# A change to a kernel

A Trainium2 kernel in raw Bass. Each change is traced through the code before it is run; then its result is given, and at the end why.

## The inputs

From the reference program:

~~~python
kernel_name = 'mk_decoder_postln_d1_seqx_r4_e032c2'
~~~

The reference program's inputs, by name, type and shape:

~~~text
x: float32 [4, 1024, 256]
ctx_1024: float32 [4, 154, 256]
L0_attn_Wq: float32 [256, 256]
L0_attn_Wk: float32 [256, 256]
L0_attn_Wv: float32 [256, 256]
L0_attn_Wo: float32 [256, 256]
L0_xattn_Wq: float32 [16, 256, 16]
L0_xattn_bq: float32 [16, 16]
L0_xattn_Wk: float32 [16, 256, 16]
L0_xattn_bk: float32 [16, 16]
L0_xattn_Wv: float32 [16, 256, 16]
L0_xattn_bv: float32 [16, 16]
L0_xattn_Wo: float32 [256, 256]
L0_xattn_bo: float32 [256]
L0_ffn_w_gate: float32 [704, 256]
L0_ffn_w_up: float32 [704, 256]
L0_ffn_w_down: float32 [256, 704]
~~~

## The kernel

This version passes the check below. Parts that the changes do not touch are left out, as marked.

~~~python
import concourse.bass as bass
from concourse import mybir
from contextlib import ExitStack
FP32 = mybir.dt.float32
BF16 = mybir.dt.bfloat16
U32 = mybir.dt.uint32
ALU = mybir.AluOpType
ACT = mybir.ActivationFunctionType
X = mybir.AxisListType.X
BATCH, SEQ, HID = 4, 1024, 256
HEADS, HD = 16, 16
CTX = 154
FF = 704
WINDOW = 256
P = 128
CHUNK = 512
NCHUNK = SEQ // CHUNK
TILES = CHUNK // P
KT = HID // P
PAIRS = HEADS // 2
GROUPS = HEADS // 4
ROWS = 100
NEG = -1.0e30
EPS = 1e-5
MAGIC = 2.0 ** 22
CTXP = 160
CTX2 = CTX - P
# ... lines 28 to 32 left out
NT = BATCH * SEQ // P
ROW_LAG = 2
FILL, STEADY, DRAIN = range(3)
class Signal:
    def __init__(self, sem, per, unit=1):
        self.sem, self.per, self.unit = sem, per, unit
    def value(self, it, k):
        return it * (self.per * self.unit) + (k * self.unit + 1)
def pass_slots(rows, with_probs, with_rows):
    lag = ROW_LAG if with_probs else 0
    slots = []
    for slot in range(PAIRS + 2 if with_probs else PAIRS):
        r = slot - lag
# ... lines 46 to 51 stand in the diff
        def sb(name, shape, dt=FP32):
            return ctx.enter_context(nc.sbuf_tensor(name, shape, dt))
        def pb(name, shape, dt=FP32):
            return ctx.enter_context(nc.psum_tensor(name, shape, dt))
        owned = {"sync": [], "tensor": [], "scalar": [], "vector": [], "gpsimd": []}
        def sig(engine, name, per, unit=1):
            sem = ctx.enter_context(nc.semaphore(name))
            owned[engine].append(sem)
            return Signal(sem, per, unit)
        def scratch(name, shape, dt):
            return nc.dram_tensor(name, shape, dt, kind="Internal").ap()
        x1_d = scratch("x1_d", (BATCH * NCHUNK, CHUNK, HID), FP32)
        x2_d = scratch("x2_d", (BATCH * NCHUNK, CHUNK, HID), FP32)
        q_d = [scratch(f"q_d{c}", (2, HID, CHUNK), BF16) for c in range(NCHUNK)]
        k_d = scratch("k_d", (2, HID, WINDOW), BF16)
        kx_d = scratch("kx_d", (2, HID, CTX), BF16)
        ident = sb("ident", [P, P])
        identb = sb("identb", [P, P], BF16)
        mask_f = sb("mask_f", [P, 2, P])
        mask_q = sb("mask_q", [P, 4, P], BF16)
# ... lines 72 to 75 left out
        ones3 = sb("ones3", [3, CHUNK], BF16)
        minus1 = sb("minus1", [P, 1])
        nmean_f = [sb(f"nmean_f{i}", [P, 1]) for i in range(2)]
        pow_c = sb("pow_c", [P, TILES])
# ... lines 80 to 82 left out
        area_f = sb("area_f", [P, 24 * CHUNK])
        area_b = sb("area_b", [P, NCHUNK * PAIRS * CHUNK], BF16)
# ... lines 85 to 102 left out
        xtok = [carve(TILES, HID) for c in range(NCHUNK)]
        probs = [carve(3, CHUNK) for i in range(4)]
        o_tok = [carve(TILES, GROUPS, 4, HD) for c in range(NCHUNK)]
        res = [carve(TILES, HID) for c in range(NCHUNK)]
        carve = carver(area_b)
        q_rows = [carve(PAIRS, CHUNK) for c in range(NCHUNK)]
# ... lines 109 to 116 left out
        k_lo = sb("k_lo", [P, KT, WINDOW], BF16)
# ... lines 118 to 121 left out
        v_sb = sb("v_sb", [P, 2, HEADS, 32])
# ... lines 123 to 126 left out
        nm_hi = [sb(f"nm_hi{c}", [HEADS, CHUNK], BF16) for c in range(NCHUNK)]
        nm_lo = [sb(f"nm_lo{c}", [HEADS, CHUNK], BF16) for c in range(NCHUNK)]
        oT_raw = [sb(f"oT_raw{i}", [P, CHUNK]) for i in range(2)]
        rsum = [sb(f"rsum{i}", [P, TILES, 4, 1]) for i in range(2)]
        o_hi = sb("o_hi", [P, KT, CHUNK], BF16)
        o_lo = sb("o_lo", [P, KT, CHUNK], BF16)
        stats = sb("stats", [P, TILES, 6])
        meanvar = sb("meanvar", [P, TILES, 2])
        carry = sb("carry", [P, 1])
        var_eps = sb("var_eps", [P, TILES])
        rstd = sb("rstd", [P, TILES])
        psum = pb("psum", [P, 8, CHUNK])
        ps_t, ps_r, ps_o, ps_m = psum[:, 0:3, :], psum[:, 3:5, :], psum[:, 5, :], psum[:, 6:8, :]
# ... lines 140 to 177 left out
        w_hi_made = ctx.enter_context(nc.semaphore("w_hi_made"))
        prep_dve = ctx.enter_context(nc.semaphore("prep_dve"))
        prep_pool = ctx.enter_context(nc.semaphore("prep_pool"))
# ... lines 181 to 187 stand in the diff
                self.k_out = sig("sync", f"{ph}_k_out", 2, 16)
                self.km_in = sig("sync", f"{ph}_km_in", 6, 16)
                self.kp_in = sig("sync", f"{ph}_kp_in", 6, 16)
# ... lines 191 to 200 left out
                self.row_ps = sig("tensor", f"{ph}_row_ps", rows * n)
                self.nm_ps = sig("tensor", f"{ph}_nm_ps", n)
                self.t_ps = sig("tensor", f"{ph}_t_ps", PAIRS * n)
                self.o_ps = sig("tensor", f"{ph}_o_ps", GROUPS * n)
                self.ot_ps = sig("tensor", f"{ph}_ot_ps", GROUPS * n)
                self.of_ps = sig("tensor", f"{ph}_of_ps", KT * n)
                self.y_ps = sig("tensor", f"{ph}_y_ps", TILES * n)
# ... lines 208 to 211 left out
                self.v_sb = sig("scalar", f"{ph}_v_sb", 2)
                self.nm_hi = sig("scalar", f"{ph}_nm_hi", n)
                self.probs = sig("scalar", f"{ph}_probs", PAIRS * n)
                self.o_raw = sig("scalar", f"{ph}_o_raw", GROUPS * n)
                self.o_hi = sig("scalar", f"{ph}_o_hi", KT * n)
# ... lines 217 to 219 left out
                self.k_lo = sig("vector", f"{ph}_k_lo", 2)
                self.row_max = sig("vector", f"{ph}_row_max", rows * n)
                self.nm_lo = sig("vector", f"{ph}_nm_lo", n)
                self.o_rsum = sig("vector", f"{ph}_o_rsum", GROUPS * n)
                self.o_tok = sig("vector", f"{ph}_o_tok", GROUPS * n)
                self.o_lo = sig("vector", f"{ph}_o_lo", KT * n)
                self.res = sig("vector", f"{ph}_res", TILES * n)
                self.stat = sig("vector", f"{ph}_stat", TILES * n)
                self.aggr = sig("vector", f"{ph}_aggr", n)
                self.var = sig("vector", f"{ph}_var", n)
                self.y = sig("vector", f"{ph}_y", n)
                self.rstd = sig("gpsimd", f"{ph}_rstd", n)
        class FfnSignals:
            def __init__(self):
# ... lines 234 to 240 left out
                self.y_ps = sig("tensor", "ff_y_ps", 1)
# ... lines 242 to 264 left out
        SA, CA, F = AttentionSignals("sa", False), AttentionSignals("ca", True), FfnSignals()
# ... lines 266 to 293 left out
        def _(sp):
# ... lines 295 to 308 left out
            def attention(s, it, cross, x_d, y_d, before, stage):
                km, kp = (kx_rows_m, kx_rows_p) if cross else (k_rows_m, k_rows_p)
# ... lines 311 to 325 left out
                def load_residual(c):
                    sp.wait_ge(s.y_out[c].sem, s.y_out[c].value(it, 0))
                    if before is not None:
                        sp.wait_ge(before.y_out[c].sem, before.y_out[c].value(BATCH - 1, 1))
                    sp.dma_start(res[c][:, :, :], chunk_of(x_d, c)).then_inc(s.r_in[c].sem, 16)
# ... lines 331 to 348 left out
                def move_k(b):
                    sp.wait_ge(s.k_hi.sem, s.k_hi.value(it, 2 * b + 2))
                    sp.wait_ge(s.k_lo.sem, s.k_lo.value(it, 2 * b + 2))
# ... lines 352 to 356 left out
                def move_v(b):
                    sp.wait_ge(s.v_sb.sem, s.v_sb.value(it, 2 * b + 2))
# ... lines 359 to 363 left out
                def move_max(c):
                    b = c % 2
                    sp.wait_ge(s.nm_hi.sem, s.nm_hi.value(it, c + 1))
                    sp.wait_ge(s.nm_lo.sem, s.nm_lo.value(it, c + 1))
                    for j in range(2):
                        for part, src in enumerate((nm_hi[b], nm_lo[b])):
                            row = 96 + 2 * j + part
                            sp.dma_start(
                                q_rows[b][row:row + 1, :, :],
                                src[PAIRS * j:PAIRS * j + PAIRS, :]).then_inc(s.nm_in[b].sem, 16)
                def store(c):
                    sp.wait_ge(s.y.sem, s.y.value(it, c + 1))
                    sp.dma_start(chunk_of(y_d, c), res[c][:, :, :]).then_inc(s.y_out[c].sem, 16)
# ... lines 377 to 387 left out
                for c in range(NCHUNK):
# ... lines 389 to 393 left out
                    if stage == STEADY:
                        if c == 1:
                            sp.wait_ge(s.t_ps.sem, s.t_ps.value(it, NCHUNK * PAIRS))
# ... lines 397 to 400 left out
                        elif cross:
# ... lines 402 to 404 left out
            attention(SA, 0, False, t["x"], x1_d, None, FILL)
            with sp.Fori(0, BATCH - 1) as it:
                attention(SA, it, False, t["x"], x1_d, None, STEADY)
            attention(SA, BATCH - 1, False, t["x"], x1_d, None, DRAIN)
            attention(CA, 0, True, x1_d, x2_d, SA, FILL)
            with sp.Fori(0, BATCH - 1) as it:
                attention(CA, it, True, x1_d, x2_d, SA, STEADY)
            attention(CA, BATCH - 1, True, x1_d, x2_d, SA, DRAIN)
            for c in range(NCHUNK):
                sp.wait_ge(CA.y_out[c].sem, CA.y_out[c].value(BATCH - 1, 1))
            def slot(n, par, has, half):
# ... lines 416 to 435 left out
        def _(pe):
# ... lines 437 to 444 left out
            def attention(s, it, cross, stage):
                wq, wk, wv, wo = (CQ, CK, CV, CO) if cross else (SQ, SK, SV, SO)
                nkeys = CTX if cross else WINDOW
                km, kp = (kx_rows_m, kx_rows_p) if cross else (k_rows_m, k_rows_p)
                def weight(slot, k, lo, hi):
                    return (w_hi[:, slot, k, lo:hi], w_lo[:, slot, k, lo:hi])
# ... lines 451 to 465 stand in the diff
                    last.then_inc(s.xt_ps.sem, 1)
                def project_q(c):
                    pe.wait_ge(s.x_hi.sem, s.x_hi.value(it, c + 1))
                    pe.wait_ge(s.x_lo.sem, s.x_lo.value(it, c + 1))
                    for m in range(KT):
                        last = split_matmul(ps_m[:, m, :],
                                            [weight(wq, k, m * P, (m + 1) * P) for k in range(KT)],
                                            [(xT_hi[c % 2][:, k, :], xT_lo[c % 2][:, k, :]) for k in range(KT)],
                                            True, not cross)
                        if cross:
                            last = nc.tensor.matmul(ps_m[:, m, :], bias3[:, BQ, m * P:(m + 1) * P],
                                                    ones3[:, :], start=False, stop=True)
                        last.then_inc(s.q_ps.sem, 1)
                src_hi, src_lo = (cT_hi, cT_lo) if cross else (xT_hi[0], xT_lo[0])
                def project_k(c):
                    if cross:
                        pe.wait_ge(s.ctx_hi.sem, s.ctx_hi.value(it, c // 2 + 1))
                        pe.wait_ge(s.ctx_lo.sem, s.ctx_lo.value(it, c // 2 + 1))
                    for m in range(KT):
                        pe.wait_ge(s.q_lo.sem, s.q_lo.value(it, 2 * c + m + 1))
                        out = ps_m[:, m, 0:nkeys]
                        last = split_matmul(out, [weight(wk, k, m * P, (m + 1) * P) for k in range(KT)],
                                            [(src_hi[:, k, 0:nkeys], src_lo[:, k, 0:nkeys]) for k in range(KT)],
                                            True, not cross)
                        if cross:
                            last = nc.tensor.matmul(out, bias3[:, BK, m * P:(m + 1) * P],
                                                    ones3[:, 0:nkeys], start=False, stop=True)
                        last.then_inc(s.k_ps.sem, 1)
                def project_v(c):
                    for m in range(2):
                        pe.wait_ge(s.q_lo.sem, s.q_lo.value(it, 2 * c + m + 1))
                        a, b = m * P, min((m + 1) * P, nkeys)
                        out = ps_m[0:b - a, m, 0:HID]
                        last = split_matmul(out, [(src_hi[:, k, a:b], src_lo[:, k, a:b]) for k in range(KT)],
                                            [weight(wv, k, 0, HID) for k in range(KT)], True, not cross)
                        if cross:
# ... lines 502 to 554 stand in the diff
                    if g == 0:
# ... lines 556 to 561 stand in the diff
                        if cross:
                            last = nc.tensor.matmul(ps_t[:, j, :], kp[0:ROWS, g, j, 0:P], q, start=True, stop=True)
                        else:
                            nc.tensor.matmul(ps_t[:, j, :], kp[0:ROWS, g, j, 0:P], q, start=True, stop=False)
                            nc.tensor.matmul(ps_t[:, j, :].rearrange("p (w n) -> p w n", w=2)[:, :, 0:P],
                                             identb[:, :], mask_k[:, 0:2, :], start=False, stop=True)
                    if cross:
                        if g % 2:
                            for h in range(4):
                                gg, j = g - 1 + h // 2, h % 2
                                last = nc.tensor.matmul(ps_t[32 * h:32 * h + 32, 2, :],
                                                        kp[0:ROWS, gg, j, P:CTXP], q_rows[c][0:ROWS, gg, :],
                                                        start=True, stop=True)
                    else:
                        late = q.rearrange("p (w n) -> p w n", w=2)[:, :, P:2 * P]
                        for j in range(2):
                            nc.tensor.matmul(ps_t[:, 2, 256 * j:256 * j + 256].rearrange("p (w n) -> p w n", w=2),
                                             kp[0:ROWS, g, j, P:2 * P], late, start=j == 0, stop=False,
                                             skip_group_check=True)
                        last = nc.tensor.matmul(ps_t[:, 2, :].rearrange("p (w n) -> p w n", n=P), identb[:, :],
                                                mask_k[:, :, :], start=False, stop=True, skip_group_check=True)
                    last.then_inc(s.t_ps.sem, 1)
# ... lines 584 to 589 stand in the diff
                    for h in range(4):
                        v = vx_sb[:, 4 * grp + h, :] if cross else v_sb[:, 0, 4 * grp + h, :]
                        nc.tensor.matmul(ps_o[32 * h:32 * h + 32, :], v, pr[h // 2][:, h % 2, :],
                                         start=True, stop=False, skip_group_check=True)
                    if cross:
                        last = nc.tensor.matmul(ps_o[:, :], vx_blk[:, grp, :], pr[1][:, 2, :],
                                                start=False, stop=True, skip_group_check=True)
                    else:
                        for h in range(4):
                            late = ps_o[32 * h:32 * h + 32, :].rearrange("p (w n) -> p w n", w=2)[:, :, P:2 * P]
                            half = pr[h // 2][:, 2, 256 * (h % 2):256 * (h % 2) + 256]
                            last = nc.tensor.matmul(late, v_sb[:, 1, 4 * grp + h, :],
                                                    half.rearrange("p (w n) -> p w n", w=2),
                                                    start=False, stop=True, skip_group_check=True)
                    last.then_inc(s.o_ps.sem, 1)
                def transpose_out(c, grp):
# ... lines 606 to 631 stand in the diff
                    for tt in range(TILES):
# ... lines 633 to 641 stand in the diff
                        if cross:
                            last = nc.tensor.matmul(out, ones3[:, 0:P], bias3[:, BO, :], start=False, stop=True)
                        last.then_inc(s.y_ps.sem, 1)
                def passes(c_probs, c_rows):
                    for g, units in pass_slots(s.rows, c_probs is not None, c_rows is not None):
                        if g is not None and g < PAIRS:
                            scores(c_probs, g)
                        for n in units:
                            score_rows(c_rows, n)
                        if g is not None and g >= 2 and g % 2 == 0:
                            weigh_values(c_probs, g // 2 - 1)
# ... lines 653 to 662 stand in the diff
                    passes(c, c + 1 if more else None)
# ... lines 664 to 672 stand in the diff
                attention(SA, it, False, STEADY)
            attention(SA, BATCH - 1, False, DRAIN)
            attention(CA, 0, True, FILL)
            with pe.Fori(0, BATCH - 1) as it:
                attention(CA, it, True, STEADY)
            attention(CA, BATCH - 1, True, DRAIN)
            pe.wait_ge(wq_pool, 3 * 3)
            pe.wait_ge(CA.res.sem, CA.res.value(BATCH - 1, TILES * NCHUNK))
            pe_fills = 0
            for i in range(2):
                for k in range(KT):
                    region = psum[:, 4 * (pe_fills % 2):4 * (pe_fills % 2) + 2, :].rearrange("p b n -> p (b n)")
                    if pe_fills >= 2:
# ... lines 686 to 703 left out
            def slot(n, par, has, half):
# ... lines 705 to 713 left out
                if has(0):
                    pe.wait_ge(F.fx_hi.sem, F.fx_hi.value(n, 1))
                    pe.wait_ge(F.fx_lo.sem, F.fx_lo.value(n, 1))
                    for i, (bank, used, done) in enumerate(((ps_g, F.silu, F.g_ps), (ps_u, F.h, F.u_ps))):
                        if has(-1):
                            pe.wait_ge(used.sem, used.value(n - 1, 1))
                        for half_ in range(2):
                            cols = slice(half_ * HALF, (half_ + 1) * HALF)
                            last = split_matmul(bank[:, half_, 0:HALF],
# ... lines 723 to 734 left out
                if has(-3):
# ... lines 736 to 740 left out
                    split_matmul(ps_y[:, 0:HID], [(hT_hi[0:r, a, :], hT_lo[0:r, a, :]) for a, r in tiles],
                                 [(wdT[0][0:r, a, :], wdT[1][0:r, a, :]) for a, r in tiles],
                                 True, True).then_inc(F.y_ps.sem, 1)
            ffn_slots(pe, slot)
        @block.scalar
        def _(act):
            start_at_one(act, "scalar")
            act.wait_ge(w_loaded, 16)
            nc.scalar.copy(w_hi[:, :, :, :], w_f[:, :, :, :]).then_inc(w_hi_made, 1)
            def attention(s, it, cross, stage):
                def hi_x(c):
                    act.wait_ge(s.xt_ps.sem, s.xt_ps.value(it, c + 1))
                    nc.scalar.copy(xT_hi[c % 2][:, :, :], ps_m[:, :, :]).then_inc(s.x_hi.sem, 1)
                def hi_ctx(c):
                    act.wait_ge(s.ctx_in.sem, s.ctx_in.value(it, c // 2 + 1))
                    nc.scalar.copy(cT_hi[:, :, :], cT_f[:, :, :]).then_inc(s.ctx_hi.sem, 1)
                def hi_q(c):
                    for m in range(KT):
                        act.wait_ge(s.q_ps.sem, s.q_ps.value(it, 2 * c + m + 1))
                        nc.scalar.mul(q_hi[c % 2][:, m, :], ps_m[:, m, :], 0.25).then_inc(s.q_hi.sem, 1)
                def hi_k(c):
                    nkeys = CTX if cross else WINDOW
                    for m in range(KT):
                        act.wait_ge(s.k_ps.sem, s.k_ps.value(it, 2 * (c // 2) + m + 1))
                        nc.scalar.copy(k_hi[:, m, 0:nkeys], ps_m[:, m, 0:nkeys]).then_inc(s.k_hi.sem, 1)
                def values(c):
                    for m in range(2):
                        act.wait_ge(s.v_ps.sem, s.v_ps.value(it, 2 * (c // 2) + m + 1))
                        heads = ps_m[:, m, 0:HID].rearrange("p (h r) -> p h r", r=HD)
                        if not cross:
                            nc.scalar.copy(v_sb[:, m, :, 0:HD], heads).then_inc(s.v_sb.sem, 1)
                        elif m == 0:
                            nc.scalar.copy(vx_sb[:, :, 0:HD], heads).then_inc(s.v_sb.sem, 1)
                        else:
# ... lines 775 to 790 stand in the diff
                    banks = 3 if not cross or g % 2 else 2
                    nc.scalar.activation(probs[g % 4][:, 0:banks, :], ps_t[:, 0:banks, :],
                                         ACT.Exp).then_inc(s.probs.sem, 1)
                def raw_out(c, grp):
                    act.wait_ge(s.o_ps.sem, s.o_ps.value(it, c * GROUPS + grp + 1))
                    act.wait_ge(s.ot_ps.sem, s.ot_ps.value(it, max(0, c * GROUPS + grp - 1)))
                    nc.scalar.copy(oT_raw[grp % 2][:, :], ps_o[:, :]).then_inc(s.o_raw.sem, 1)
                def hi_heads(c):
                    for k in range(KT):
# ... lines 800 to 806 stand in the diff
                            exps(c_probs, g)
# ... lines 808 to 824 stand in the diff
                attention(SA, it, False, STEADY)
            attention(SA, BATCH - 1, False, DRAIN)
            attention(CA, 0, True, FILL)
            with act.Fori(0, BATCH - 1) as it:
                attention(CA, it, True, STEADY)
            attention(CA, BATCH - 1, True, DRAIN)
            for f, (hi, _, bank) in enumerate(weight_fills()):
                act.wait_ge(wt_ps, f + 1)
                nc.scalar.copy(hi, bank).then_inc(wt_hi, 1)
            def slot(n, par, has, half):
                if has(-3):
                    act.wait_ge(F.ht_ps.sem, F.ht_ps.value(n - 3, 1))
                    nc.scalar.copy(hT_hi[:, :, :], ps_h[:, 0:FFT * P].rearrange("p (a n) -> p a n", n=P)
# ... lines 838 to 844 left out
                if has(-4):
                    act.wait_ge(F.rstd.sem, F.rstd.value(n - 4, 1))
                    act.wait_ge(F.shift.sem, F.shift.value(n - 4, 1))
                    if has(-6):
                        act.wait_ge(F.y_out[par].sem, F.y_out[par].value(half(-6), 1))
# ... lines 850 to 857 left out
                if has(1):
                    act.wait_ge(F.xt_ps.sem, F.xt_ps.value(n + 1, 1))
                    nc.scalar.copy(fT_hi[1 - par][:, :, :], ps_x[:, 0:HID].rearrange("p (k n) -> p k n", k=KT)
# ... lines 861 to 863 left out
        def _(dve):
# ... lines 865 to 874 left out
            nc.vector.tensor_copy(identb[:, :], ident[:, :])
            nc.vector.tensor_copy(mask_q[:, :, :], mask_f[:, 0:1, :].to_broadcast([P, 4, P]))
            nc.vector.tensor_copy(mask_k[:, :, :], mask_f[:, 1:2, :].to_broadcast([P, 4, P]))
            dve.wait_ge(prep_pool, 1)
            for g in range(PAIRS):
                nc.vector.tensor_copy(k_rows_p[96:ROWS, g, :, :], sel_f[96:ROWS, :, :])
                nc.vector.tensor_copy(kx_rows_p[96:ROWS, g, :, 0:CTX], sel_f[96:ROWS, :, 0:CTX])
# ... lines 882 to 886 left out
            for part in (1, 0):
                out = bias3 if part == 0 else bias_r
                link(nc.vector.scalar_tensor_tensor(out[:, :, :], bias_p[:, part], bias_e[:, part:part + 1],
                                                    bias_r[:, :, :], ALU.mult, ALU.add))
# ... lines 891 to 898 left out
            for i, w in enumerate((wg_f[0], wg_f[1], wd_f)):
# ... lines 900 to 908 left out
                flat = w[:, :, :].rearrange("p a k -> p (a k)")
                link(nc.vector.tensor_scalar(magic.bitcast(U32), flat.bitcast(U32), 0x7F800000, 0x00400000,
                                             ALU.bitwise_and, ALU.bitwise_or))
                nc.vector.tensor_scalar(magic, magic, 1.5, MAGIC, ALU.max, ALU.mult).then_inc(wq_steps, 1)
            def attention(s, it, cross, stage):
                def lo_x(c):
                    dve.wait_ge(s.x_hi.sem, s.x_hi.value(it, c + 1))
                    nc.vector.tensor_tensor(xT_lo[c % 2][:, :, :], ps_m[:, :, :], xT_hi[c % 2][:, :, :],
                                                             ALU.subtract).then_inc(s.x_lo.sem, 1)
                def lo_q(c):
                    for m in range(KT):
                        dve.wait_ge(s.q_hi.sem, s.q_hi.value(it, 2 * c + m + 1))
                        nc.vector.scalar_tensor_tensor(
                            q_lo[c % 2][:, m, :], ps_m[:, m, :], 0.25, q_hi[c % 2][:, m, :], ALU.mult, ALU.subtract).then_inc(s.q_lo.sem, 1)
                def lo_k(c):
                    nkeys = CTX if cross else WINDOW
                    for m in range(KT):
                        dve.wait_ge(s.k_hi.sem, s.k_hi.value(it, 2 * (c // 2) + m + 1))
                        nc.vector.tensor_tensor(
# ... lines 928 to 946 stand in the diff
                    heads = ps_m[:, grp % 2, :].rearrange("p (t h r) -> p t h r", t=TILES, h=4)
                    nc.vector.reciprocal(rsum[grp % 2][:, :, :, :], heads[:, :, :, HD:HD + 1]).then_inc(s.o_rsum.sem, 1)
                    dve.wait_ge(s.o_rsum.sem, s.o_rsum.value(it, c * GROUPS + grp + 1))
                    nc.vector.tensor_tensor(
                        o_tok[c][:, :, grp, :, :], heads[:, :, :, 0:HD],
                        rsum[grp % 2][:, :, :, :].to_broadcast([P, TILES, 4, HD]), ALU.mult).then_inc(s.o_tok.sem, 1)
# ... lines 953 to 965 stand in the diff
                        nc.vector.bn_stats(stats[:, tt, :], res[c][:, tt, :]).then_inc(s.stat.sem, 1)
                    dve.wait_ge(s.stat.sem, s.stat.value(it, (c + 1) * TILES))
                    nc.vector.memset(carry[:, :], 0.0)
                    for tt in range(TILES):
                        last = nc.vector.bn_aggr(meanvar[:, tt, :], stats[:, tt, :])
                    last.then_inc(s.aggr.sem, 1)
                    dve.wait_ge(s.aggr.sem, s.aggr.value(it, c + 1))
                    nc.vector.tensor_scalar(var_eps[:, :], meanvar[:, :, 1], EPS, None, ALU.add).then_inc(s.var.sem, 1)
                    dve.wait_ge(s.rstd.sem, s.rstd.value(it, c + 1))
                    for tt in range(TILES):
                        last = nc.vector.tensor_scalar(res[c][:, tt, :], res[c][:, tt, :], meanvar[:, tt, 0:1],
                                                       rstd[:, tt:tt + 1], ALU.subtract, ALU.mult)
                    last.then_inc(s.y.sem, 1)
                def passes(c_probs, c_rows):
                    for g, units in pass_slots(s.rows, c_probs is not None, c_rows is not None):
# ... lines 981 to 983 left out
                            normalise(c_probs, (g - 3) // 2)
                def lo_ctx(c):
# ... lines 986 to 1003 stand in the diff
                    passes(c, c + 1 if more else None)
# ... lines 1005 to 1012 stand in the diff
                attention(SA, it, False, STEADY)
            attention(SA, BATCH - 1, False, DRAIN)
            attention(CA, 0, True, FILL)
            with dve.Fori(0, BATCH - 1) as it:
                attention(CA, it, True, STEADY)
            attention(CA, BATCH - 1, True, DRAIN)
            for f, (hi, lo, bank) in enumerate(weight_fills()):
                dve.wait_ge(wt_hi, f + 1)
                nc.vector.tensor_tensor(lo, bank, hi, ALU.subtract).then_inc(wt_lo, 1)
# ... lines 1022 to 1034 left out
            def add_magic(n, absolute, steps, total, norm, magic, summed):
# ... lines 1036 to 1038 left out
                nc.vector.tensor_tensor(summed[:, :], norm[:, :], magic[:, :], ALU.add).then_inc(total.sem, 1)
            def slot(n, par, has, half):
# ... lines 1041 to 1050 left out
                if has(2):
                    dve.wait_ge(F.xf_in[par].sem, F.xf_in[par].value(half(2), 1))
# ... lines 1053 to 1069 left out
                if has(-3):
                    dve.wait_ge(F.y_ps.sem, F.y_ps.value(n - 3, 1))
                    dve.wait_ge(F.xr_in[1 - par].sem, F.xr_in[1 - par].value(half(-3), 1))
# ... lines 1073 to 1086 left out
        def _(pool):
# ... lines 1088 to 1110 left out
            for i, w in enumerate((wg_f[0], wg_f[1], wd_f)):
                pool.wait_ge(wq_steps, i + 1)
                blocks = w[:, :, :].rearrange("p a (b n) -> p (a b) n", n=BLK)
                flat = w[:, :, :].rearrange("p a k -> p (a k)")
# ... lines 1115 to 1152 left out
def kernel(x, ctx_1024, L0_attn_Wq, L0_attn_Wk, L0_attn_Wv, L0_attn_Wo, L0_xattn_Wq, L0_xattn_bq, L0_xattn_Wk,
# ... lines 1154 to 1158 left out
    def rows(w):
# ... lines 1160 to 1191 left out
~~~

## The check

Each version is built for the chip and then run in the instruction-level simulator with its race detector on. The run must end, and the outputs must be finite and agree with the reference within bounds. A version can fail by a data race, a semaphore race, a deadlock, NaN or inf, wrong values, a read of memory that it has not written, or a refusal by the build. The simulator fills memory that was never written with NaN and refuses most reads of bytes that still belong to an earlier tile.

## Change 1, to the kernel above

~~~diff
--- before.py
+++ after.py
@@ -46,6 +46,11 @@
         units = range(r * rows // PAIRS, (r + 1) * rows // PAIRS) if with_rows and 0 <= r < PAIRS else range(0)
         slots.append((slot if with_probs else None, units))
     return slots
+def row_unit(n, cross):
+    if cross:
+        return n // PAIRS, n % PAIRS, 1
+    window, r = n // 12, n % 12
+    return (2 * window, 2 * r, 2) if r < 4 else (2 * window + 1, r - 4, 1)
 def build_program(nc, t):
     ctx = ExitStack()
     with ctx, nc.allow_non_contiguous_dma(reason="small strided weight loads"):
@@ -181,7 +186,7 @@
         prepared = ctx.enter_context(nc.semaphore("prepared"))
         class AttentionSignals:
             def __init__(self, ph, cross):
-                n, rows = NCHUNK, 16 if cross else 12
+                n, rows = NCHUNK, 32 if cross else 24
                 self.rows = rows
                 self.x_in = [sig("sync", f"{ph}_x_in{c}", 1, 16) for c in range(n)]
                 self.ctx_in = sig("sync", f"{ph}_ctx_in", 1 if cross else 0, 16)
@@ -451,15 +456,13 @@
                 def transpose_x(c):
                     x_in = s.x_in[c % 2]
                     pe.wait_ge(x_in.sem, x_in.value(it, c // 2 + 1))
-                    if c >= 1:
-                        pe.wait_ge(s.nm_lo.sem, s.nm_lo.value(it, c))
-                    if c >= 2:
-                        pe.wait_ge(s.o_tok.sem, s.o_tok.value(it, (c - 1) * GROUPS))
-                    elif c == 1:
-                        pe.wait_ge(s.k_lo.sem, s.k_lo.value(it, 2))
-                    elif cross:
-                        pe.wait_ge(SA.res.sem, SA.res.value(BATCH - 1, NCHUNK * TILES))
                     for k in range(KT):
+                        if c >= 2:
+                            pe.wait_ge(s.o_tok.sem, s.o_tok.value(it, (c - 2) * GROUPS + 3 + k))
+                        elif c == 1:
+                            pe.wait_ge(s.k_lo.sem, s.k_lo.value(it, k + 1))
+                        elif cross:
+                            pe.wait_ge(SA.res.sem, SA.res.value(BATCH - 1, NCHUNK * TILES))
                         for tt in range(TILES):
                             last = nc.tensor.transpose(ps_m[:, k, tt * P:(tt + 1) * P],
                                                        xtok[c % 2][:, tt, k * P:(k + 1) * P], ident[:, :])
@@ -502,53 +505,39 @@
                             last = nc.tensor.matmul(out, ones3[:, 0:b - a], bias3[:, BV, :],
                                                     start=False, stop=True)
                         last.then_inc(s.v_ps.sem, 1)
-                def project(c):
-                    transpose_x(c)
-                    project_q(c)
-                    if c % 2 == 0:
-                        project_k(c)
-                    else:
-                        project_v(c)
                 def score_rows(c, n):
                     if n == 0:
                         q_in = s.q_in[c % 2]
                         pe.wait_ge(q_in.sem, q_in.value(it, 3 * (c // 2) + 3))
                         if c % 2 == 0:
                             pe.wait_ge(s.km_in.sem, s.km_in.value(it, 6 * (c // 2) + 6))
-                    pe.wait_ge(s.row_max.sem, s.row_max.value(it, c * s.rows + n))
+                        if c >= 1:
+                            pe.wait_ge(s.res.sem, s.res.value(it, (c - 1) * TILES))
+                    pe.wait_ge(s.row_max.sem, s.row_max.value(it, max(0, c * s.rows + n - 1)))
+                    tt, g0, np_ = row_unit(n, cross)
+                    q = [q_rows[c % 2][0:96, g0 + i, tt * P:(tt + 1) * P] for i in range(np_)]
                     if cross:
-                        tt, g0, np_ = n // 4, n % 4 * 2, 2
+                        last = nc.tensor.matmul(ps_r[:, n % 2, 0:2 * CTX].rearrange("p (j n) -> p j n", j=2),
+                                                q[0], km[0:96, g0, :, 0:CTX], start=True, stop=True)
+                    elif np_ == 2:
+                        for i in range(2):
+                            nc.tensor.matmul(
+                                ps_r[:, n % 2, 256 * i:256 * i + 256].rearrange("p (j n) -> p j n", j=2), q[i],
+                                km[0:96, g0 + i, :, 0:P], start=i == 0, stop=False, skip_group_check=True)
+                        last = nc.tensor.matmul(ps_r[:, n % 2, :].rearrange("p (j n) -> p j n", n=P),
+                                                identb[:, :], mask_q[:, :, :], start=False, stop=True,
+                                                skip_group_check=True)
                     else:
-                        tt, r = n // 6 * 2, n % 6
-                        tt, g0, np_ = (tt, r * 4, 4) if r < 2 else (tt + 1, (r - 2) * 2, 2)
-                    q = [q_rows[c % 2][0:96, g0 + i, tt * P:(tt + 1) * P] for i in range(np_)]
-                    for i in range(np_):
-                        if cross:
-                            last = nc.tensor.matmul(ps_r[:, i, 0:2 * CTX].rearrange("p (j n) -> p j n", j=2),
-                                                    q[i], km[0:96, g0 + i, :, 0:CTX], start=True, stop=True)
-                        elif np_ == 4:
-                            half = ps_r[:, i // 2, 256 * (i % 2):256 * (i % 2) + 256]
-                            nc.tensor.matmul(half.rearrange("p (j n) -> p j n", j=2), q[i],
-                                             km[0:96, g0 + i, :, 0:P], start=i % 2 == 0, stop=False,
-                                             skip_group_check=True)
-                            if i % 2:
-                                last = nc.tensor.matmul(ps_r[:, i // 2, :].rearrange("p (j n) -> p j n", n=P),
-                                                        identb[:, :], mask_q[:, :, :], start=False, stop=True,
-                                                        skip_group_check=True)
-                        else:
-                            bank = ps_r[:, i, :].rearrange("p (j n) -> p j n", j=2)
-                            nc.tensor.matmul(bank, q[i], km[0:96, g0 + i, :, :], start=True, stop=False)
-                            last = nc.tensor.matmul(bank[:, :, P:2 * P], identb[:, :], mask_q[:, 0:2, :],
-                                                    start=False, stop=True)
+                        bank = ps_r[:, n % 2, :].rearrange("p (j n) -> p j n", j=2)
+                        nc.tensor.matmul(bank, q[0], km[0:96, g0, :, :], start=True, stop=False)
+                        last = nc.tensor.matmul(bank[:, :, P:2 * P], identb[:, :], mask_q[:, 0:2, :],
+                                                start=False, stop=True)
                     last.then_inc(s.row_ps.sem, 1)
                 def transpose_max(c):
                     pe.wait_ge(s.row_max.sem, s.row_max.value(it, (c + 1) * s.rows))
-                    if c == 0:
-                        pe.wait_ge(s.k_lo.sem, s.k_lo.value(it, 1))
-                    else:
-                        pe.wait_ge(s.o_tok.sem, s.o_tok.value(it, (c - 1) * GROUPS + 3))
+                    pe.wait_ge(s.o_raw.sem, s.o_raw.value(it, c * GROUPS))
                     for tt in range(TILES):
-                        last = nc.tensor.transpose(ps_m[0:HEADS, 0, tt * P:(tt + 1) * P],
+                        last = nc.tensor.transpose(ps_o[0:HEADS, tt * P:(tt + 1) * P],
                                                    nmax[c % 2][:, tt, :, :].rearrange("p j g -> p (j g)"), ident[:, :])
                     last.then_inc(s.nm_ps.sem, 1)
                 def scores(c, g):
@@ -556,6 +545,7 @@
                         pe.wait_ge(s.nm_in[c].sem, s.nm_in[c].value(it, 4))
                         if c == 0:
                             pe.wait_ge(s.kp_in.sem, s.kp_in.value(it, 6))
+                        pe.wait_ge(s.o_lo.sem, s.o_lo.value(it, c * KT))
                     pe.wait_ge(s.probs.sem, s.probs.value(it, c * PAIRS + g))
                     q = q_rows[c][0:ROWS, g, :]
                     for j in range(2):
@@ -584,6 +574,8 @@
                 def weigh_values(c, grp):
                     pe.wait_ge(s.probs.sem, s.probs.value(it, c * PAIRS + 2 * grp + 2))
                     pe.wait_ge(s.o_raw.sem, s.o_raw.value(it, c * GROUPS + grp))
+                    if grp == 0:
+                        pe.wait_ge(s.nm_lo.sem, s.nm_lo.value(it, c + 1))
                     if cross and c == 0 and grp == 0:
                         pe.wait_ge(s.vx_in.sem, s.vx_in.value(it, 4))
                     pr = [probs[(2 * grp + i) % 4] for i in range(2)]
@@ -606,26 +598,22 @@
                     pe.wait_ge(s.o_raw.sem, s.o_raw.value(it, c * GROUPS + grp + 1))
                     if grp >= 2:
                         pe.wait_ge(s.o_tok.sem, s.o_tok.value(it, c * GROUPS + grp - 1))
+                    elif c == 0:
+                        pe.wait_ge(s.v_sb.sem, s.v_sb.value(it, grp + 1))
+                    elif stage == STEADY:
+                        pe.wait_ge(s.k_lo.sem, s.k_lo.value(it, 2 + grp + 1))
                     else:
-                        pe.wait_ge(s.res.sem, s.res.value(it, max(0, c * TILES - 1 + grp)))
-                        if c == 0:
-                            pe.wait_ge(s.v_sb.sem, s.v_sb.value(it, grp + 1))
+                        pe.wait_ge(s.o_tok.sem, s.o_tok.value(it, 3 + grp))
                     for tt in range(TILES):
                         last = nc.tensor.transpose(ps_m[:, grp % 2, tt * P:(tt + 1) * P],
                                                    oT_raw[grp % 2][:, tt * P:(tt + 1) * P], ident[:, :])
                     last.then_inc(s.ot_ps.sem, 1)
                 def transpose_heads(c):
                     pe.wait_ge(s.o_tok.sem, s.o_tok.value(it, (c + 1) * GROUPS))
-                    if c == 0:
-                        pe.wait_ge(s.nm_lo.sem, s.nm_lo.value(it, 2))
                     for k in range(KT):
-                        if stage == STEADY and c == 0:
-                            pe.wait_ge(s.k_lo.sem, s.k_lo.value(it, 2 + k + 1))
-                        elif stage == STEADY:
-                            pe.wait_ge(s.v_sb.sem, s.v_sb.value(it, 2 + k + 1))
                         for tt in range(TILES):
                             last = nc.tensor.transpose(
-                                ps_m[:, k, tt * P:(tt + 1) * P],
+                                ps_t[:, k, tt * P:(tt + 1) * P],
                                 o_tok[c][:, tt, 2 * k:2 * k + 2, :, :].rearrange("p g h r -> p (g h r)"), ident[:, :])
                         last.then_inc(s.of_ps.sem, 1)
                 def project_out(c):
@@ -633,9 +621,7 @@
                         if tt == 0:
                             pe.wait_ge(s.o_hi.sem, s.o_hi.value(it, (c + 1) * KT))
                             pe.wait_ge(s.o_lo.sem, s.o_lo.value(it, (c + 1) * KT))
-                        if tt >= 2:
-                            pe.wait_ge(s.res.sem, s.res.value(it, c * TILES + tt - 1))
-                        out = ps_m[:, tt % 2, 0:HID]
+                        out = ps_r[:, tt // 2, HID * (tt % 2):HID * (tt % 2) + HID]
                         cols = slice(tt * P, (tt + 1) * P)
                         last = split_matmul(out, [(o_hi[:, k, cols], o_lo[:, k, cols]) for k in range(KT)],
                                             [weight(wo, k, 0, HID) for k in range(KT)], True, not cross)
@@ -653,10 +639,14 @@
                         if g is not None and g >= 3 and g % 2:
                             transpose_out(c_probs, (g - 3) // 2)
                 if stage == FILL:
-                    project(0)
+                    transpose_x(0)
+                    project_q(0)
+                    project_k(0)
                     passes(None, 0)
                     transpose_max(0)
-                    project(1)
+                    transpose_x(1)
+                    project_q(1)
+                    project_v(1)
                     return
                 for c in range(NCHUNK):
                     more = c == 0 or stage == STEADY
@@ -664,9 +654,15 @@
                     if more:
                         transpose_max(c + 1)
                     if stage == STEADY:
-                        project(c + 2)
+                        transpose_x(c + 2)
                     transpose_heads(c)
+                    if stage == STEADY:
+                        project_q(c + 2)
                     project_out(c)
+                    if stage == STEADY and c == 0:
+                        project_k(c + 2)
+                    elif stage == STEADY:
+                        project_v(c + 2)
             pe.wait_ge(prepared, 1)
             attention(SA, 0, False, FILL)
             with pe.Fori(0, BATCH - 1) as it:
@@ -775,16 +771,7 @@
                             nc.scalar.copy(vx_tmp[:, :], ps_m[0:CTX2, 1, 0:HID]).then_inc(s.v_sb.sem, 1)
                 def hi_max(c):
                     act.wait_ge(s.nm_ps.sem, s.nm_ps.value(it, c + 1))
-                    nc.scalar.copy(nm_hi[c % 2][:, :], ps_m[0:HEADS, 0, :]).then_inc(s.nm_hi.sem, 1)
-                def split(c):
-                    hi_x(c)
-                    if cross and c % 2 == 0:
-                        hi_ctx(c)
-                    hi_q(c)
-                    if c % 2 == 0:
-                        hi_k(c)
-                    else:
-                        values(c)
+                    nc.scalar.copy(nm_hi[c % 2][:, :], ps_o[0:HEADS, :]).then_inc(s.nm_hi.sem, 1)
                 def exps(c, g):
                     act.wait_ge(s.t_ps.sem, s.t_ps.value(it, c * PAIRS + g + 1))
                     act.wait_ge(s.o_ps.sem, s.o_ps.value(it, max(0, c * GROUPS + g // 2 - 1)))
@@ -800,7 +787,7 @@
                         act.wait_ge(s.of_ps.sem, s.of_ps.value(it, c * KT + k + 1))
                         if k == 0:
                             act.wait_ge(s.y_ps.sem, s.y_ps.value(it, c * TILES))
-                        nc.scalar.copy(o_hi[:, k, :], ps_m[:, k, :]).then_inc(s.o_hi.sem, 1)
+                        nc.scalar.copy(o_hi[:, k, :], ps_t[:, k, :]).then_inc(s.o_hi.sem, 1)
                 def passes(c_probs):
                     for g in range(PAIRS + 2):
                         if g < PAIRS:
@@ -808,17 +795,31 @@
                         if g >= 2 and g % 2 == 0:
                             raw_out(c_probs, g // 2 - 1)
                 if stage == FILL:
-                    split(0)
+                    hi_x(0)
+                    if cross:
+                        hi_ctx(0)
+                    hi_q(0)
+                    hi_k(0)
                     hi_max(0)
-                    split(1)
+                    hi_x(1)
+                    hi_q(1)
+                    values(1)
                     return
                 for c in range(NCHUNK):
                     passes(c)
                     if c == 0 or stage == STEADY:
                         hi_max(c + 1)
                     if stage == STEADY:
-                        split(c + 2)
+                        hi_x(c + 2)
                     hi_heads(c)
+                    if stage == STEADY:
+                        if cross and c == 0:
+                            hi_ctx(c + 2)
+                        hi_q(c + 2)
+                        if c == 0:
+                            hi_k(c + 2)
+                        else:
+                            values(c + 2)
             act.wait_ge(prepared, 1)
             attention(SA, 0, False, FILL)
             with act.Fori(0, BATCH - 1) as it:
@@ -928,19 +929,14 @@
                             k_lo[:, m, 0:nkeys], ps_m[:, m, 0:nkeys], k_hi[:, m, 0:nkeys], ALU.subtract).then_inc(s.k_lo.sem, 1)
                 def maxima(c, n):
                     dve.wait_ge(s.row_ps.sem, s.row_ps.value(it, c * s.rows + n + 1))
-                    if cross:
-                        tt, g0, np_ = n // 4, n % 4 * 2, 2
-                        scores_ = ps_r[:, :, 0:2 * CTX].rearrange("p g (j n) -> p g j n", j=2)
-                    else:
-                        tt, r = n // 6 * 2, n % 6
-                        tt, g0, np_ = (tt, r * 4, 4) if r < 2 else (tt + 1, (r - 2) * 2, 2)
-                        flat = ps_r[:, :, :].rearrange("p b n -> p (b n)")
-                        scores_ = flat.rearrange("p (g j n) -> p g j n", g=np_, j=2)
+                    tt, g0, np_ = row_unit(n, cross)
+                    width = 2 * CTX if cross else CHUNK
+                    scores_ = ps_r[:, n % 2, 0:width].rearrange("p (g j n) -> p g j n", g=np_, j=2)
                     out = nmax[c % 2][:, tt, :, g0:g0 + np_].rearrange("p j g -> p g j")
                     nc.vector.tensor_reduce(out, scores_, X, ALU.max, negate=True).then_inc(s.row_max.sem, 1)
                 def lo_max(c):
                     dve.wait_ge(s.nm_hi.sem, s.nm_hi.value(it, c + 1))
-                    nc.vector.tensor_tensor(nm_lo[c % 2][:, :], ps_m[0:HEADS, 0, :], nm_hi[c % 2][:, :],
+                    nc.vector.tensor_tensor(nm_lo[c % 2][:, :], ps_o[0:HEADS, :], nm_hi[c % 2][:, :],
                                                               ALU.subtract).then_inc(s.nm_lo.sem, 1)
                 def normalise(c, grp):
                     dve.wait_ge(s.ot_ps.sem, s.ot_ps.value(it, c * GROUPS + grp + 1))
@@ -953,13 +949,14 @@
                 def lo_heads(c):
                     for k in range(KT):
                         dve.wait_ge(s.o_hi.sem, s.o_hi.value(it, c * KT + k + 1))
-                        nc.vector.tensor_tensor(o_lo[:, k, :], ps_m[:, k, :], o_hi[:, k, :],
+                        nc.vector.tensor_tensor(o_lo[:, k, :], ps_t[:, k, :], o_hi[:, k, :],
                                                                  ALU.subtract).then_inc(s.o_lo.sem, 1)
                 def layer_norm(c):
                     dve.wait_ge(s.r_in[c].sem, s.r_in[c].value(it, 1))
                     for tt in range(TILES):
                         dve.wait_ge(s.y_ps.sem, s.y_ps.value(it, c * TILES + tt + 1))
-                        nc.vector.tensor_tensor(res[c][:, tt, :], ps_m[:, tt % 2, 0:HID],
+                        nc.vector.tensor_tensor(res[c][:, tt, :],
+                                                ps_r[:, tt // 2, HID * (tt % 2):HID * (tt % 2) + HID],
                                                 res[c][:, tt, :], ALU.add).then_inc(s.res.sem, 1)
                     for tt in range(TILES):
                         dve.wait_ge(s.res.sem, s.res.value(it, c * TILES + tt + 1))
@@ -986,18 +983,16 @@
                     dve.wait_ge(s.ctx_hi.sem, s.ctx_hi.value(it, c // 2 + 1))
                     nc.vector.tensor_tensor(cT_lo[:, :, :], cT_f[:, :, :], cT_hi[:, :, :],
                                             ALU.subtract).then_inc(s.ctx_lo.sem, 1)
-                def split(c):
-                    lo_x(c)
-                    if cross and c % 2 == 0:
-                        lo_ctx(c)
-                    lo_q(c)
-                    if c % 2 == 0:
-                        lo_k(c)
                 if stage == FILL:
-                    split(0)
+                    lo_x(0)
+                    if cross:
+                        lo_ctx(0)
+                    lo_q(0)
+                    lo_k(0)
                     passes(None, 0)
                     lo_max(0)
-                    split(1)
+                    lo_x(1)
+                    lo_q(1)
                     return
                 for c in range(NCHUNK):
                     more = c == 0 or stage == STEADY
@@ -1005,8 +1000,14 @@
                     if more:
                         lo_max(c + 1)
                     if stage == STEADY:
-                        split(c + 2)
+                        lo_x(c + 2)
                     lo_heads(c)
+                    if stage == STEADY:
+                        if cross and c == 0:
+                            lo_ctx(c + 2)
+                        lo_q(c + 2)
+                        if c == 0:
+                            lo_k(c + 2)
                     layer_norm(c)
             attention(SA, 0, False, FILL)
             with dve.Fori(0, BATCH - 1) as it:
~~~

### Trace

1. Hunks in order.
- `row_unit`: one or two pairs per row unit.
- `AttentionSignals`: rows become 32 (cross) and 24 (self).
- `transpose_x`: per-bank waits; the `nm_lo` wait goes.
- `project` is removed.
- `score_rows`: one ps_r bank per unit (`n % 2`), `row_max` wait at n-1, new `res` wait.
- `transpose_max`: into ps_o (bank 5).
- `scores`: new `o_lo` wait.
- `weigh_values`: new `nm_lo` wait.
- `transpose_out`: new ps_m waits.
- `transpose_heads`: into ps_t banks 0 and 1, waits dropped.
- `project_out`: into ps_r (banks 3, 4), `res` wait dropped.
- PE, ACT and DVE stage orders: `project` and `split` are unrolled and interleaved with the output work. The ACT and DVE readers follow the new banks.

2. `row_unit` and shapes. Self: n=0..3 gives tt 0, g0 0,2,4,6, two pairs; n=4..11 gives tt 1, g0 0..7; n=12 starts tt 2; n=23 is tt 3, g0 7. That covers four tiles of eight pairs. The `maxima` width of 512 splits into (2,2,128) or (1,2,256), matching the offset `256 * i` and `bank` j-halves. Cross: n=0..31 gives tt n//8, with 308 columns, inside one bank. `pass_slots` hands out exactly 24 or 32 units. Shapes and coverage agree.

3. Is a ps_r bank free at each row unit? `value(it,k)` means k increments after earlier iterations, with semaphores starting at one. Unit n reuses the bank of n-2, so it needs c*rows+n-1 increments, the printed count. For n=0 and c=0, `max(0, -1)` gives 0. At a chunk start the previous `transpose_max` already required all earlier maxima. The new tenants are the `project_out` results: c=1 rows at iteration it wait `res.value(it,0)`, all former residual adds; c=2 rows wait for 4. Row units therefore do not overwrite pending output.

4. ps_o. `transpose_max(c+1)` waits `o_raw.value(it,(c+1)*GROUPS)`, so ACT has copied every group. ACT copies `nm_hi`, DVE follows on `nm_hi`, and `weigh_values` group 0 waits `nm_lo.value(it, c + 1)`. For c=0 of iteration 1 that is the third increment, made by iteration 0's `lo_max(2)`. Order holds.

5. ps_t. `transpose_heads(c)` waits for all o_tok of c; the last `weigh_values` had waited for all eight `probs`, so the exp reads of banks 0 to 2 are done. k=0 and k=1 use separate banks. The next `scores` waits `o_lo.value(it, c * KT)`: 2 increments for c=1, the whole earlier iteration for c=0. DVE reads after `o_hi`. This line closes reuse of banks 0 and 1.

6. ps_m. `transpose_x(2)` waits o_tok 3 and 4, the last readers of banks 6 and 7; c=3 waits 7 and 8. At c=1 in FILL it waits k_lo 1, 2. `transpose_out` at c=0 waits v_sb 1, 2, which in iteration 1 is iteration 0's third and fourth increment, from `values(3)`. At STEADY c=1 it waits k_lo 3 and 4, from `lo_k(2)`. At DRAIN c=1 it waits o_tok 3, 4. `project_q` waits x_lo and `project_k`/`project_v` wait q_lo per bank. Nothing open remains there.

7. Does the interleaving deadlock? STEADY c=0: PE runs transpose_x, transpose_heads, project_q, project_out, project_k; ACT hi_x, hi_heads, hi_q, hi_k; DVE lo_x, lo_heads, lo_q, lo_k, layer_norm. Each wait points to an earlier item of another queue. `project_out` no longer waits on `res`, so DVE may delay layer_norm past lo_k without a cycle. At c=1, ACT ends with values and DVE goes from lo_q to layer_norm; also acyclic. The SP order is partly left out and this change does not alter it.

8. `project_out` and `layer_norm`. The output is `ps_r[:, tt // 2, HID * (tt % 2):...]`: tt=0 is bank 3 columns 0-255, tt=1 bank 3 columns 256-511, tt=2 and 3 the halves of bank 4. Each tt ends with `last.then_inc(s.y_ps.sem, 1)`. DVE waits `s.y_ps.value(it, c * TILES + tt + 1)` and reads that half. Question: may DVE read the tt=0 half of bank 3 while PE writes the tt=1 half? The columns are disjoint and tt=1's bit clearing does not erase tt=0's data, so the numbers alone would survive. But both touch the same bank in all four quadrants.

9. Is there an ordering from DVE's tt=0 read to PE's tt=1 write, or the reverse? PE's waits inside `project_out` are o_hi and o_lo at tt=0 only; the `res` wait is gone. DVE's wait for tt=0 needs one `y_ps` increment, which fires before tt=1's matmuls finish. Neither order is forced. The PSUM page of the Trainium skill states that a TensorE write and a VectorE read in one bank and quadrant collide, disjoint columns included, with an error and mostly wrong reads.

10. Does program order elsewhere hide it? At STEADY c=0 it does: DVE passes `lo_k(2)`, which follows `k_hi`, then `k_ps`, issued by PE after `project_out(0)`, and matmuls complete in order. At STEADY c=1 `lo_q(3)` depends on `project_q(3)`, which precedes `project_out(1)`, so layer_norm(1) can start after the first y_ps. In DRAIN, `lo_heads(c)` leads straight to `layer_norm(c)`, also open. So SA iteration 0, c=1 is the first place: DVE's add for tt=0 overlaps PE's twelve or so matmuls for tt=1, and the same recurs in bank 4 for tt=2, 3. Before the change, tt alternated banks and `res` guarded reuse.

11. Can the reuse from DRAIN c=0 to c=1 also race? `transpose_heads(1)` waits o_tok of chunk 1, made by DVE after layer_norm(0), so `project_out(1)` is safe.

12. Ranking: one fault stands, the unguarded sharing of banks 3 and 4 between PE writes and DVE reads at STEADY c=1 and DRAIN. Deadlock and wrong operands are not supported by the lines. What remains uncertain is whether the detector judges disjoint columns of one bank as a conflict. The forecast is a PSUM bank conflict reported as a data race, in SA's first steady iteration at c=1.

Verdict before the run: it fails with a data race (chance of passing: 30 in 100).

### Result

The version failed with a data race.

~~~text
PsumBankConflict: PSUM bank conflict (core 0): DVE READ(psum) and the earlier PE WRITE(psum) both use PSUM bank 3, partitions 0-31, and nothing orders them: the earlier instruction is PE instruction #556 and engine DVE is only synchronized with PE instructions through #550.
Prior Instruction I-1536 :  PE Matmult out=[dt.float32@psum_set+1792:[[4096, 128], [1, 256]]] in=[dt.bfloat16@w_hi_set+1792:[[4096, 128], [1, 256]], dt.bfloat16@o_lo_set+640:[[1024, 128], [1, 128]]] start_tensor_calc=False stop_tensor_calc=True tile_size=(128, 128) tile_position=(0, 0)  update:S[sa_y_ps]++1
Current Instruction I-5276 : DVE TensorTensor wait:S[sa_y_ps]>=R[DVE_tmp_5158] out=[dt.float32@area_f_set+11264:[[12288, 128], [1, 256]]] in=[dt.float32@psum_set+1536:[[4096, 128], [1, 256]], dt.float32@area_f_set+11264:[[12288, 128], [1, 256]]] op=AluOpType.add  update:S[sa_res]++1
~~~

## Trying a fix

Steps 8 to 10 found it. PE #556 writes psum columns from 1792, tt=1's half of bank 3, while DVE reads tt=0's half from 1536; its `sa_y_ps` wait covers PE only through #550. The read must wait for both halves of its bank.

~~~diff
--- before.py
+++ after.py
@@ -955,5 +955,5 @@
                     dve.wait_ge(s.r_in[c].sem, s.r_in[c].value(it, 1))
                     for tt in range(TILES):
-                        dve.wait_ge(s.y_ps.sem, s.y_ps.value(it, c * TILES + tt + 1))
+                        dve.wait_ge(s.y_ps.sem, s.y_ps.value(it, c * TILES + tt // 2 * 2 + 2))
                         nc.vector.tensor_tensor(res[c][:, tt, :],
                                                 ps_r[:, tt // 2, HID * (tt % 2):HID * (tt % 2) + HID],
~~~

The counts become 2, 2, 4, 4 within a chunk, so bank 3 is read after both its writes and bank 4 likewise; PE may fill bank 4 while DVE reads bank 3. PE issues all four without waiting on those reads, so no cycle arises, and later row units already wait on `res`. The remaining risk is a hidden second fault in the interleaved order, chiefly against the left-out SP lines. Chance of passing: 87 in 100.

The patched version passed the check.

The pass confirms that the new count orders these reads and that the interleaved engine order ends without deadlock, the risk that rested on left-out SP lines; it is no run on a chip. The patch cures the fault. It gives up the overlap of DVE's first add per bank with PE's second half. A PE wait on `res` instead would deadlock at STEADY c=0, where `layer_norm` follows `lo_k`.

## Why change 1 failed

The deciding rule is in the Trainium skill's PSUM page: two engines may not use one bank and quadrant at once, even at disjoint columns. On a chip an overlap of these accesses would raise the error and could give wrong sums. Before the change, neighbouring results alternated banks by `tt % 2`, and `s.res.value(it, c * TILES + tt - 1)` guarded reuse from tt=2 on.

The trace in hindsight. The trace's forecast was right, and for the right cause. Steps 8 to 10 decided it.

One figure is doubtful. Step 10's "twelve or so matmuls for tt=1" rested on the left-out `split_matmul`; the message puts tt=1's last matmul at #556 and the synchronized point at #550, so likely six. The conclusion does not depend on it.

The result settles the doubt in step 12: the detector does count disjoint columns of one bank as a conflict. Step 7 left unprinted SP lines open; the patched version keeps the engine order and ends its run without deadlock. The DRAIN overlap named in step 10 was not run separately; the new wait covers it too.

To carry over. When a change packs several matmul outputs into one PSUM bank, check that every read of that bank by another engine is ordered against every write to it in the same quadrant, at disjoint columns too: either the read waits for the write, or the write waits for the read.
